# A change to a kernel

A Trainium2 kernel in Tile for eight cores. Each change is traced through the code before it is run; then its result is given, and at the end why.

## The inputs

From the reference program:

~~~python
kernel_name = 'mk_conv_preact_d1_conv_nchw384_r2_1af4f1'
_drawn_inputs = setup_float32
def setup_float32(seed: int=0):
    np.random.seed(seed)
    _w = jnp.asarray
    def _rec_inputs():
        import jax
        import jax.numpy as jnp
        _gk = jax.random.key(0)
        x = -0.0003483 + 1 * jax.random.normal(jax.random.fold_in(_gk, 1), (16, 192, 48, 48), jnp.float32)
        return x
    x = _rec_inputs()
    def _L0_conv_setup():
        import jax, jax.numpy as jnp
        import numpy as np
        EPS = 1e-12
        key = jax.random.key(0)
        k1, k2, k3 = jax.random.split(key, 3)
        b, c, H, W = (16, 192, 48, 48)
        heads = 8
        x = jax.random.normal(k1, (b, c, H, W), dtype=jnp.float32)
        w_qkv = jax.random.normal(k2, (c, 3 * c), dtype=jnp.float32) / np.sqrt(c)
        temperature = jnp.ones((1, heads, 1, 1), dtype=jnp.float32)
        w_out = jax.random.normal(k3, (c, c), dtype=jnp.float32) / np.sqrt(c)
        b_out = jnp.zeros((c,), dtype=jnp.float32)
        return {'x': x, 'w_qkv': w_qkv, 'temperature': temperature, 'w_out': w_out, 'b_out': b_out}
    _L0_conv_all = _L0_conv_setup()
    _L0_conv_in = {k: v for k, v in _L0_conv_all.items() if k in ('w_qkv', 'temperature', 'w_out', 'b_out')}
    del _L0_conv_all
    return {'x': x, 'L0_conv_w_qkv': _L0_conv_in['w_qkv'], 'L0_conv_temperature': _L0_conv_in['temperature'], 'L0_conv_w_out': _L0_conv_in['w_out'], 'L0_conv_b_out': _L0_conv_in['b_out']}
def setup_float32(seed=0):
    import zlib
    import numpy as np
    out = dict(_drawn_inputs(seed))
    spreads = {'L0_conv_temperature': (1.0, 0.2), 'L0_conv_b_out': (0.0, 0.1)}
    factors = {}
    for name, (base, spread) in spreads.items():
        noise = np.random.default_rng([zlib.crc32(name.encode()), seed]).standard_normal(out[name].shape)
        drawn = base * np.exp(spread * noise) if base else spread * noise
        out[name] = jnp.asarray(drawn.astype(out[name].dtype))
    for name, factor in factors.items():
        out[name] = (out[name] * factor).astype(out[name].dtype)
    return out
def setup_inputs():
    return {k: jnp.asarray(v).astype(jnp.bfloat16) for k, v in setup_float32(0).items()}
~~~

## The kernel

This version passes the check below.

~~~python
import numpy as np
import ml_dtypes
from concourse import mybir
from concourse import bass
from concourse.masks import make_identity
from concourse.libnrt import (
    PhysicalAddress,
    get_dma_mask_from_physical,
    logical_to_physical_core_id,
)
BF = mybir.dt.bfloat16
F32 = mybir.dt.float32
ALU = mybir.AluOpType
ACTF = mybir.ActivationFunctionType
ENG = mybir.EngineType
AX = mybir.AxisListType
PSUM = bass.MemoryType.PSUM
NB = 2
N = 2304
CH = 96
NBLK = N // 128
CUTS = ((0, 384, 896, 1408, 1856, N), (0, 768, 1536, 1920, N))
GROUPS = ((1,), (4, 5), (2, 3), (6, 7))
LSC = 2.0**24
BIG = 2.0**46
ROWK = float(np.sqrt(1.0 / (72.0 * N)))
def input_shard_spec():
    return {"x": (("core_a", "core_b", "hbm"), None, None, None)}
def _senders(arm):
    base = arm.logical - arm.logical % 8
    dst = logical_to_physical_core_id(base, arm.node_id_4)
    masks = {}
    for r in range(1, 8):
        src = logical_to_physical_core_id(base + r, arm.node_id_4)
        masks[r] = get_dma_mask_from_physical(src, dst)
    pa = PhysicalAddress.from_phys(dst, node_id=arm.node_id_4)
    return masks, dict(pid=pa.pnc, routing_id=pa.rid)
def _constants(nc):
    ident = np.eye(CH, dtype=np.float32)
    grp = np.arange(CH) // 6
    same = (grp[:, None] == grp[None, :]).astype(np.float32)
    f32 = np.concatenate([ident, same / (6.0 * N)], axis=1)
    hsel = (np.arange(CH)[None, :] // 24 == np.arange(4)[:, None]).astype(np.float32)
    b16 = np.zeros((CH, 5 * CH), np.float32)
    b16[:, 0:CH] = same
    b16[:, CH : 2 * CH] = same - 12.0 * ident
    b16[0, 2 * CH : 3 * CH] = 1.0
    b16[1:5, 2 * CH : 3 * CH] = hsel
    for t in range(2):
        b16[0, (3 + t) * CH : (4 + t) * CH] = -BIG
        b16[1:5, (3 + t) * CH : (4 + t) * CH] = BIG * hsel
    bf = lambda a: np.ascontiguousarray(a).astype(ml_dtypes.bfloat16)
    return (
        nc.inline_tensor(np.ascontiguousarray(f32), name="tab_f32"),
        nc.inline_tensor(bf(b16), name="tab_b16"),
    )
def kernel(tc, ins, outs):
    nc = tc.nc
    x, wqkv, temp = ins["x"], ins["L0_conv_w_qkv"], ins["L0_conv_temperature"]
    wout, bout = ins["L0_conv_w_out"], ins["L0_conv_b_out"]
    xv = x.rearrange("b (t p) h w -> b p t (h w)", t=2)
    ov = outs[0].rearrange("(r b) (t p) h w -> b p r t (h w)", b=NB, t=2)
    tab_f, tab_b = _constants(nc)
    with (
        tc.sbuf_pool(name="cst", bufs=1) as cst,
        tc.sbuf_pool(name="big", bufs=1) as big,
        tc.sbuf_pool(name="wk", bufs=2) as wk,
        tc.tile_pool(name="ps", bufs=2, space=PSUM) as ps,
    ):
        recv = []
        for b in range(NB):
            for p in range(len(CUTS[b]) - 1):
                w = CUTS[b][p + 1] - CUTS[b][p]
                recv.append([big.tile([CH, len(g), 2, w], BF, name=f"recv{b}_{p}_{g[0]}") for g in GROUPS])
        flat = [t for row in recv for t in row]
        identb = cst.tile([CH, CH], BF, name="identb")
        make_identity(nc, identb[:])
        xs = [big.tile([CH, 2, N], BF, name=f"x{b}") for b in range(NB)]
        for k, (a, e) in enumerate(
            ((0, 256), (256, 768), (768, 1280), (1280, 1792), (1792, N))
        ):
            (nc.scalar if k in (1, 3) else nc.sync).dma_start(
                out=xs[0][:, :, a:e], in_=xv[0, :, :, a:e]
            )
        nc.scalar.preload_act_table_set("natural_log_exp_and_others")
        tf = cst.tile([CH, 2 * CH], F32, name="tf")
        nc.sync.dma_start(out=tf[:], in_=tab_f[:])
        tb = cst.tile([CH, 5 * CH], BF, name="tb")
        nc.sync.dma_start(out=tb[:], in_=tab_b[:])
        wsb = cst.tile([CH, 2, 576], BF, name="wsb")
        nc.sync.dma_start(out=wsb[:], in_=wqkv.rearrange("(t p) j -> p t j", t=2))
        tmp = cst.tile([CH, 8], BF, name="tmp")
        bo = cst.tile([1, 192], BF, name="bo")
        with nc.allow_non_contiguous_dma(reason="eight values on every partition"):
            nc.scalar.dma_start(
                out=tmp[:], in_=temp.rearrange("a h c d -> a (h c d)").to_broadcast([CH, 8])
            )
        nc.scalar.dma_start(out=bo[:], in_=bout.rearrange("(a j) -> a j", a=1))
        wo = cst.tile([CH, 2, 192], BF, name="wo")
        nc.sync.dma_start(out=wo[:], in_=wout.rearrange("(t p) j -> p t j", t=2))
        for a, e in ((0, N // 2), (N // 2, N)):
            nc.sync.dma_start(out=xs[1][:, :, a:e], in_=xv[1, :, :, a:e])
        pid = nc.sync.partition_id()
        identf = tf[:, 0:CH]
        bd = tf[:, CH : 2 * CH]
        rowc = tb[:, 0 : 2 * CH].rearrange("p (k c) -> p k c", k=2)
        warm = cst.tile([128, 256], BF, name="warm")
        nc.vector.memset(warm[:], 0.0)
        xts = []
        for b in range(NB):
            xt = big.tile([128, NBLK, 193], BF, name=f"xt{b}")
            nc.vector.memset(xt[:, :, 192:193], 1.0)
            xts.append(xt)
        ones = cst.tile([CH, CH], BF, name="ones")
        nc.gpsimd.memset(ones[:], 1.0)
        epsc = cst.tile([CH, 3], F32, name="epsc")
        nc.gpsimd.memset(epsc[:, 0:1], 1e-5)
        nc.gpsimd.memset(epsc[:, 1:2], float(np.log(2.0) * 12))
        nc.gpsimd.memset(epsc[:, 2:3], 2.0**-63)
        res = [
            [
                big.tile([CH, 2, CUTS[b][p + 1] - CUTS[b][p]], BF, name=f"res{b}_{p}")
                for p in range(len(CUTS[b]) - 1)
            ]
            for b in range(NB)
        ]
        wvt = cst.tile([CH, 2, 192], BF, name="wvt")
        wkt = cst.tile([CH, 2, 192], BF, name="wkt")
        for i in range(2):
            nc.gpsimd.tensor_tensor(
                wkt[:, i].rearrange("p (h d) -> p h d", h=8),
                wsb[:, i, 192:384].rearrange("p (h d) -> p h d", h=8),
                tmp[:].rearrange("p (h a) -> p h a", a=1).to_broadcast([CH, 8, 24]),
                ALU.mult,
            )
        ga, gb = [None, None], [None, None]
        class Unit:
            def __init__(self, b, k, m):
                self.b, self.k, self.m = b, k, m
            def tr(self, tag="py"):
                self.pt = ps.tile([128, 2, 2, CH], BF, name="pt", tag=tag, bufs=2)
                for j in range(self.m):
                    for t in range(2):
                        nc.tensor.transpose(
                            self.pt[:, j, t, :],
                            xs[self.b][:, t, (self.k + j) * 128 : (self.k + j + 1) * 128],
                            identb[:],
                        )
            def ev(self, eng):
                dst = xts[self.b][:, self.k : self.k + self.m, 0:192]
                src = self.pt[:, 0 : self.m].rearrange("p m t c -> p m (t c)")
                if eng == "v":
                    nc.vector.tensor_copy(dst, src)
                else:
                    nc.scalar.copy(dst, src)
            def mm(self):
                b, xt = self.b, xts[self.b]
                if self.k == 0:
                    ga[b] = ps.tile([CH, 193], F32, name="ga", tag="ga", bufs=1)
                    gb[b] = ps.tile([CH, 193], F32, name="gb", tag="gb", bufs=1)
                for j in range(self.k, self.k + self.m):
                    sp = j == NBLK - 1
                    nc.tensor.matmul(
                        ga[b][:], lhsT=xt[:, j, 0:CH], rhs=xt[:, j], start=j == 0, stop=sp,
                        skip_group_check=True,
                    )
                    nc.tensor.matmul(
                        gb[b][:, CH:193], lhsT=xt[:, j, CH:192], rhs=xt[:, j, CH:193],
                        start=j == 0, stop=sp, skip_group_check=True,
                    )
        units = [[Unit(b, 2 * u, 2) for u in range(NBLK // 2)] for b in range(NB)]
        def dummy(k, w=128):
            wp = ps.tile([128, 256], F32, name="wp", tag="t", bufs=2)
            for _ in range(k):
                nc.tensor.matmul(
                    wp[:, 0:w], lhsT=warm[:, 0:128], rhs=warm[:, 0:w], start=True, stop=True
                )
        def pv_tr():
            pv[0] = ps.tile([CH, 2, 2, CH], BF, name="pv", tag="py", bufs=2)
            for t in range(2):
                for ct in range(2):
                    nc.tensor.transpose(
                        pv[0][:, t, ct, :],
                        wsb[:, ct, 384 + CH * t : 384 + CH * (t + 1)],
                        identb[:],
                    )
        def pv_ev():
            nc.vector.tensor_copy(wvt[:].rearrange("p t (c k) -> p t c k", c=2), pv[0][:])
        pv = [None]
        def chain(b, at):
            a, bb = ga[b], gb[b]
            sb = wk.tile([CH, 2], BF, name="sb")
            st = wk.tile([CH, 2, 2], F32, name="st")
            junk = wk.tile([CH, CH], BF, name="junk")
            raw = wk.tile([CH, CH], F32, name="raw")
            nc.scalar.copy(sb[:, 1:2], bb[:, 192:193])
            nc.vector.tensor_copy(st[:, 0, 0:1], a[:, 192:193])
            nc.vector.scalar_tensor_tensor(
                junk[:], a[:, 0:CH], 1.0, identf, ALU.mult, ALU.mult, accum_out=st[:, 1, 0:1]
            )
            nc.scalar.copy(raw[:], a[:, CH:192])
            nc.scalar.copy(sb[:, 0:1], a[:, 192:193])
            nc.vector.tensor_copy(st[:, 0, 1:2], bb[:, 192:193])
            nc.vector.scalar_tensor_tensor(
                junk[:], bb[:, CH:192], 1.0, identf, ALU.mult, ALU.mult, accum_out=st[:, 1, 1:2]
            )
            at("stats")
            rp = ps.tile([1, 2, 2, CH], F32, name="rp", tag="sm", bufs=2)
            for t in range(2):
                nc.tensor.matmul(
                    rp[:, :, t, :], lhsT=sb[:, t : t + 1], rhs=rowc, start=True, stop=True,
                    skip_group_check=True,
                )
            nc.tensor.matmul(
                bb[:, 0:CH], lhsT=raw[:], rhs=identf, start=False, stop=False,
                skip_group_check=True,
            )
            so = ps.tile([CH, 2, 2], F32, name="so", tag="sm", bufs=2)
            nc.tensor.matmul(so[:], lhsT=bd, rhs=st[:], start=True, stop=True)
            rw = wk.tile([1, 2, 2, CH], BF, name="rw")
            nc.scalar.activation(rw[:], rp[:], ACTF.Copy, scale=ROWK)
            at("so")
            dv = wk.tile([CH, 2], F32, name="dv")
            mq = wk.tile([CH, 2], F32, name="mq")
            nm = wk.tile([CH, 2], BF, name="nm")
            for t in range(2):
                nc.vector.tensor_scalar(
                    mq[:, t : t + 1], so[:, 0, t : t + 1], so[:, 0, t : t + 1],
                    so[:, 1, t : t + 1], ALU.mult, ALU.subtract,
                )
            nc.vector.tensor_scalar(nm[:], so[:, 0, :], -1.0, None, ALU.mult)
            nc.scalar.activation(dv[:], mq[:], ACTF.Ln, scale=-1.0, bias=epsc[:, 0:1])
            nc.scalar.activation(dv[:], dv[:], ACTF.Exp, scale=-0.5)
            at("var")
            for k in range(2):
                ra, rb = rw[:, k], rw[:, 1 - k]
                nc.tensor.matmul(
                    a[:, 0:192], lhsT=ra[:, 0], rhs=rb.rearrange("p t c -> p (t c)"),
                    start=False, stop=k == 1, skip_group_check=True,
                )
                nc.tensor.matmul(
                    bb[:, 0:192], lhsT=ra[:, 1], rhs=rb.rearrange("p t c -> p (t c)"),
                    start=False, stop=k == 1, skip_group_check=True,
                )
            gs = wk.tile([CH, 2, 192], BF, name="gs")
            nc.vector.tensor_scalar(gs[:, 0], a[:, 0:192], dv[:, 0:1], None, ALU.mult)
            nc.scalar.mul(gs[:, 1], bb[:, 0:192], dv[:, 1:2])
            dw = wk.tile([CH, 2, 384], BF, name="dw")
            dk = wk.tile([CH, 2, 192], BF, name="dk")
            for i in (1, 0):
                nc.vector.tensor_scalar(
                    dw[:, i], wsb[:, i, 0:384], dv[:, i : i + 1], None, ALU.mult
                )
                nc.scalar.mul(dk[:, i], wkt[:, i], dv[:, i : i + 1])
            at("gs")
            tk = ps.tile([CH, 2, 192], F32, name="tk", tag="t", bufs=2)
            tp = ps.tile([CH, 2, 192], F32, name="tp", tag="t", bufs=2)
            for dst, c in ((tk, 192), (tp, 0)):
                for i in range(2):
                    for j in range(2):
                        nc.tensor.matmul(
                            dst[:, i], lhsT=gs[:, j, CH * i : CH * (i + 1)],
                            rhs=wsb[:, j, c : c + 192], start=j == 0, stop=j == 1,
                            skip_group_check=True,
                        )
            sp = ps.tile([CH, 386], F32, name="sp", tag="sm", bufs=2)
            nc.tensor.matmul(
                sp[:, 0:192], lhsT=tb[0:5, 2 * CH : 3 * CH], rhs=tb[0:5, 3 * CH : 5 * CH],
                start=True, stop=False, skip_group_check=True,
            )
            at("T")
            tq = wk.tile([CH, 2, 192], BF, name="tq")
            prk = wk.tile([CH, 2, 192], BF, name="prk")
            prq = wk.tile([CH, 2, 192], BF, name="prq")
            nc.vector.tensor_tensor(prk[:], tk[:], dw[:, :, 192:384], ALU.mult)
            for i in range(2):
                nc.scalar.copy(tq[:, i], tp[:, i])
                nc.vector.tensor_tensor(prq[:, i], tq[:, i], dw[:, i, 0:192], ALU.mult)
            at("pr")
            for i in range(2):
                for t in range(2):
                    nc.tensor.matmul(
                        sp[:, 384 + t : 385 + t],
                        lhsT=prk[:, i, CH * t : CH * (t + 1)], rhs=ones[:, 0:1],
                        start=False, stop=False, skip_group_check=True,
                    )
            for i in range(2):
                for t in range(2):
                    nc.tensor.matmul(
                        sp[:, CH * t : CH * (t + 1)],
                        lhsT=dk[:, i, CH * t : CH * (t + 1)],
                        rhs=tq[:, i, CH * t : CH * (t + 1)],
                        start=False, stop=False, skip_group_check=True,
                    )
            for i in range(2):
                nc.tensor.matmul(
                    sp[:, 192:384], lhsT=ones[:], rhs=prq[:, i],
                    start=False, stop=i == 1, skip_group_check=True,
                )
            at("norm")
            nr = wk.tile([CH, 194], F32, name="nr")
            nc.scalar.activation(nr[:], sp[:, 192:386], ACTF.Ln, scale=LSC, bias=epsc[:, 2:3])
            nc.scalar.activation(nr[:], nr[:], ACTF.Exp, scale=-0.5, bias=epsc[:, 1:2])
            nrk = wk.tile([CH, 2], F32, name="nrk")
            lo = wk.tile([CH, 2, CH], F32, name="lo")
            lj = wk.tile([CH, 2, CH], F32, name="lj")
            ng = wk.tile([CH, 2], F32, name="ng")
            ex = wk.tile([CH, 2, CH], BF, name="ex")
            sm = wk.tile([CH, 2], F32, name="smx")
            aa = wk.tile([CH, 2, CH], BF, name="aa")
            at("rn")
            nc.vector.scalar_tensor_tensor(
                lo[:].rearrange("p t c -> p (t c)"), nr[:, 0:192], 1e12, sp[:, 0:192],
                ALU.min, ALU.mult,
            )
            nc.vector.tensor_scalar(nrk[:], nr[:, 192:194], 1e12, -1.0, ALU.min, ALU.mult)
            for t in range(2):
                nc.vector.tensor_scalar(
                    lj[:, t], lo[:, t], nrk[:, t : t + 1], None, ALU.mult, ALU.min,
                    accum_out=ng[:, t : t + 1],
                )
                nc.scalar.activation(
                    ex[:, t], lj[:, t], ACTF.Exp, scale=-1.0,
                    bias=ng[:, t : t + 1], accum_out=sm[:, t : t + 1],
                )
            at("exp")
            for t in range(2):
                nc.vector.reciprocal(sm[:, t : t + 1], sm[:, t : t + 1])
                nc.vector.tensor_scalar(aa[:, t], ex[:, t], sm[:, t : t + 1], None, ALU.mult)
            at("aa")
            ct = wk.tile([CH, 2, 192], BF, name="ct")
            ms = wk.tile([CH, 2, 192], BF, name="ms")
            cps = [ps.tile([CH, 192], F32, name="cp", tag="sm", bufs=2) for _ in range(2)]
            mps = [ps.tile([CH, 192], F32, name="mp", tag="t", bufs=2) for _ in range(2)]
            for t in range(2):
                nc.tensor.matmul(cps[t][:], lhsT=aa[:, t], rhs=wvt[:, t], start=True, stop=True)
                nc.scalar.copy(ct[:, t], cps[t][:])
            at("ct")
            for t in range(2):
                for i in range(2):
                    nc.tensor.matmul(
                        mps[i][:], lhsT=ct[:, t, CH * i : CH * (i + 1)], rhs=wo[:, t],
                        start=t == 0, stop=t == 1, skip_group_check=True,
                    )
            ys = first(b)
            at("mp")
            nc.vector.tensor_scalar(ms[:, 0], mps[0][:], dv[:, 0:1], None, ALU.mult)
            nc.scalar.mul(ms[:, 1], mps[1][:], dv[:, 1:2])
            at("ms")
            bp = ps.tile([CH, 2], F32, name="bp", tag="sm", bufs=2)
            for t in range(2):
                nc.tensor.matmul(
                    bp[:, t : t + 1], lhsT=bo[:, CH * t : CH * (t + 1)], rhs=ones[0:1, 0:1],
                    start=t == 0, stop=False, skip_group_check=True,
                )
            bias = wk.tile([CH, 2], F32, name="bias")
            outp[b] = (ms, bias)
            part(b, ys, 0, 0)
            for i in range(2):
                for t in range(2):
                    nc.tensor.matmul(
                        bp[:, t : t + 1], lhsT=ms[:, i, CH * t : CH * (t + 1)],
                        rhs=nm[:, i : i + 1], start=False, stop=i == 1, skip_group_check=True,
                    )
            part(b, ys, 0, 1)
            part(b, ys, 1, 0)
            part(b, ys, 1, 1)
            nc.vector.tensor_copy(bias[:], bp[:])
            evac(b, 0, 0, ys, False)
        outp = [None, None]
        def span(b, p, c):
            w = CUTS[b][p + 1] - CUTS[b][p]
            n = -(-w // 512)
            w //= n
            lo = CUTS[b][p] + c * w
            return n, w, lo, lo + w
        def part(b, ys, t, i, p=0, c=0, start=None, stop=None):
            n, w, lo, hi = span(b, p, c)
            nc.tensor.matmul(
                ys[t][:, 0:w], lhsT=outp[b][0][:, i, CH * t : CH * (t + 1)],
                rhs=xs[b][:, i, lo:hi], start=(i == 0 and t == 0) if start is None else start,
                stop=i == 1,
            )
        def first(b):
            n, w, lo, hi = span(b, 0, 0)
            ys = [
                ps.tile([CH, 512], F32, name="y", tag=("py", "sm")[t], bufs=2) for t in range(2)
            ]
            nc.tensor.matmul(
                ys[1][:, 0:w], lhsT=identb[:], rhs=xs[b][:, 1, lo:hi], start=True, stop=False
            )
            return ys
        def evac(b, p, c, ys, add, stage=None):
            n, w, lo, hi = span(b, p, c)
            bias = outp[b][1]
            dst = res[b][p][:, :, c * w : (c + 1) * w]
            if stage in (None, 1):
                nc.vector.scalar_tensor_tensor(
                    dst[:, 0], ys[0][:, 0:w], bias[:, 0:1], xs[b][:, 0, lo:hi], ALU.add, ALU.add
                )
            if stage in (None, 2):
                nc.scalar.activation(dst[:, 1], ys[1][:, 0:w], ACTF.Identity, bias=bias[:, 1:2])
            if stage in (None, 3):
                if add:
                    nc.vector.tensor_tensor(dst[:, 1], dst[:, 1], xs[b][:, 1, lo:hi], ALU.add)
                if c == n - 1:
                    send(b, p)
        def apply(b, p, c):
            ys = []
            for t in range(2):
                ys.append(ps.tile([CH, 512], F32, name="y", tag=("py", "t")[t], bufs=2))
                for i in range(2):
                    part(b, ys, t, i, p, c, i == 0)
            evac(b, p, c, ys, True)
        def send(b, p):
            s = b * (len(CUTS[0]) - 1) + p
            for arm in tc.SwitchCoreId([ENG.Pool], n=256):
                masks, to = _senders(arm)
                r = arm.logical % 8
                if r:
                    g = next(k for k, q in enumerate(GROUPS) if r in q)
                    cc.remote_dma(
                        recv[s][g][:, r - GROUPS[g][0]], res[b][p][:],
                        remote_sem=cc.sems[len(GROUPS) * s + g], dma_engine_mask=masks[r], **to,
                    )
                elif s == 0:
                    cc.wait_entry_barrier(synchronizes=[])
        def collect(b, p, g):
            s = b * (len(CUTS[0]) - 1) + p
            for arm in tc.SwitchCoreId([ENG.Pool], n=256):
                masks, to = _senders(arm)
                if arm.logical % 8 == 0:
                    cc.wait_inc(
                        cc.sems[len(GROUPS) * s + g],
                        sum(bin(masks[q]).count("1") for q in GROUPS[g]),
                        acquire=[recv[s][g][:]],
                    )
            lo, hi = CUTS[b][p], CUTS[b][p + 1]
            for k, r in enumerate(GROUPS[g]):
                nc.sync.dma_start(
                    out=ov[b][:, r, :, lo:hi], in_=recv[s][g][:, k], cond=(pid == 0)
                )
        def own(b, p):
            lo, hi = CUTS[b][p], CUTS[b][p + 1]
            nc.sync.dma_start(out=ov[b][:, 0, :, lo:hi], in_=res[b][p][:], cond=(pid == 0))
        U = units[1]
        hooks0 = {
            "stats": lambda: (U[0].tr(), dummy(6), U[0].ev("a")),
            "so": lambda: (U[1].tr(), dummy(2), pv_tr()),
            "var": lambda: (U[1].ev("v"), pv_ev()),
            "gs": lambda: (dummy(8), U[2].tr()),
            "T": lambda: U[0].mm(),
            "pr": lambda: U[2].ev("a"),
            "norm": lambda: (
                U[3].tr("t"), U[4].tr("t"), U[1].mm(), U[5].tr(), U[2].mm(),
                U[3].ev("v"), U[4].ev("v"),
            ),
            "rn": lambda: (U[5].ev("a"), U[3].mm(), U[6].tr(), U[4].mm(), U[5].mm()),
            "exp": lambda: (U[6].ev("v"), U[7].tr(), U[6].mm()),
            "aa": lambda: U[7].ev("v"),
            "ct": lambda: U[8].tr(),
            "mp": lambda: U[7].mm(),
            "ms": lambda: U[8].ev("v"),
        }
        keep = {}
        def late(p, stage):
            if stage == 0:
                ys = keep[p] = [
                    ps.tile([CH, 512], F32, name="y", tag=("py", "t")[t], bufs=2) for t in range(2)
                ]
                for t in range(2):
                    for i in range(2):
                        part(0, ys, t, i, p, 0, i == 0)
            else:
                evac(0, p, 0, keep[p], True, stage)
        hooks1 = {
            "stats": lambda: dummy(12),
            "so": lambda: dummy(10),
            "gs": lambda: dummy(10),
            "T": lambda: dummy(8),
            "norm": lambda: (late(3, 0), late(4, 0), late(3, 1)),
            "rn": lambda: late(3, 2),
            "exp": lambda: late(3, 3),
            "aa": lambda: (late(4, 2), late(4, 1), late(4, 3)),
            "ct": lambda: dummy(4),
            "mp": lambda: dummy(6),
        }
        with tc.collective(
            replica_groups=[list(range(8))], shared_outs=[t[:] for t in flat],
            sems=len(GROUPS) * len(recv),
        ) as cc:
            with tc.manual_schedule(engines={ENG.PE, ENG.DVE, ENG.Activation, ENG.Pool, ENG.SP}):
                dummy(9, 256)
                live = []
                for k, u in enumerate(units[0]):
                    u.tr(("py", "sm")[k % 2])
                    u.ev("v")
                    if k == 0:
                        dummy(3)
                    live.append(u)
                    if len(live) > 2:
                        live.pop(0).mm()
                for u in live:
                    u.mm()
                chain(0, lambda k: hooks0.get(k, lambda: None)())
                apply(0, 1, 0)
                U[8].mm()
                apply(0, 2, 0)
                chain(1, lambda k: hooks1.get(k, lambda: None)())
                for p, c in ((0, 1), (1, 0), (1, 1), (2, 0), (3, 0)):
                    apply(1, p, c)
                for b, seq in (
                    (0, "O0 A0 O1 B0 A1 O2 C0 D0 A2 B1 B2 C1 D1 C2 D2 O3 A3 B3 O4 A4 B4 C3 D3"),
                    (1, "O0 A0"),
                    (0, "C4 D4"),
                    (1, "O1 A1 B0 C0 D0 O2 A2 B1 O3 A3 C1 D1 B2 B3 C2 D2 C3 D3"),
                ):
                    for k, p in ((e[0], int(e[1])) for e in seq.split()):
                        if k == "O":
                            own(b, p)
                        else:
                            collect(b, p, "ABCD".index(k))
~~~

## The check

Each version is built for the chip and then run in the instruction-level simulator with its race detector on. The run must end, and the outputs must be finite and agree with the reference within bounds. A version can fail by a data race, a semaphore race, a deadlock, NaN or inf, wrong values, a read of memory that it has not written, or a refusal by the build. The simulator fills memory that was never written with NaN and refuses most reads of bytes that still belong to an earlier tile. Tile gives a tile its slot at its first write; tiles of one tag take their slots in the order in which the code first writes them, while other ready work may be reordered; a deadlock over slots is found when the kernel is built. The race detector takes semaphore waits and drains, with what follows from them, as order. Queue order serves between TensorE's matmuls and transposes, except in the row-tile case below; on another engine it does not order a compute instruction's write after an earlier compute instruction's read, whatever the distance. It also counts as data races, when nothing orders them, two engines on one PSUM bank and 32-partition quadrant, reads included; two matmuls from different row tiles of one tiling mode into one bank and quadrant; and two Pool instructions in which different Q7 cores both read or both write the same 16 partitions, the cores being counted from each operand's start partition. A wait on an engine's compute instruction covers its earlier compute instructions. Most reads of SBUF or PSUM bytes last written under another tensor's name are refused, padding included.

## Change 1, to the kernel above

~~~diff
--- before.py
+++ after.py
@@ -20,10 +20,12 @@
 CH = 96
 NBLK = N // 128
 CUTS = ((0, 384, 896, 1408, 1856, N), (0, 768, 1536, 1920, N))
+PIECES = ((0, 256), (256, 768), (768, 1280), (1280, 1792), (1792, N))
+SQP = (1, 2)
 GROUPS = ((1,), (4, 5), (2, 3), (6, 7))
 LSC = 2.0**24
 BIG = 2.0**46
-ROWK = float(np.sqrt(1.0 / (72.0 * N)))
+ROWK = float(np.sqrt(N / 72.0))
 def input_shard_spec():
     return {"x": (("core_a", "core_b", "hbm"), None, None, None)}
 def _senders(arm):
@@ -39,7 +41,7 @@
     ident = np.eye(CH, dtype=np.float32)
     grp = np.arange(CH) // 6
     same = (grp[:, None] == grp[None, :]).astype(np.float32)
-    f32 = np.concatenate([ident, same / (6.0 * N)], axis=1)
+    f32 = np.concatenate([ident, same / 6.0], axis=1)
     hsel = (np.arange(CH)[None, :] // 24 == np.arange(4)[:, None]).astype(np.float32)
     b16 = np.zeros((CH, 5 * CH), np.float32)
     b16[:, 0:CH] = same
@@ -76,12 +78,8 @@
         identb = cst.tile([CH, CH], BF, name="identb")
         make_identity(nc, identb[:])
         xs = [big.tile([CH, 2, N], BF, name=f"x{b}") for b in range(NB)]
-        for k, (a, e) in enumerate(
-            ((0, 256), (256, 768), (768, 1280), (1280, 1792), (1792, N))
-        ):
-            (nc.scalar if k in (1, 3) else nc.sync).dma_start(
-                out=xs[0][:, :, a:e], in_=xv[0, :, :, a:e]
-            )
+        for a, e in PIECES:
+            nc.sync.dma_start(out=xs[0][:, :, a:e], in_=xv[0, :, :, a:e])
         nc.scalar.preload_act_table_set("natural_log_exp_and_others")
         tf = cst.tile([CH, 2 * CH], F32, name="tf")
         nc.sync.dma_start(out=tf[:], in_=tab_f[:])
@@ -190,33 +188,49 @@
         def chain(b, at):
             a, bb = ga[b], gb[b]
             sb = wk.tile([CH, 2], BF, name="sb")
-            st = wk.tile([CH, 2, 2], F32, name="st")
-            junk = wk.tile([CH, CH], BF, name="junk")
+            mv = wk.tile([CH, 2, 2], F32, name="mv")
+            m2 = wk.tile([CH, 2], F32, name="m2")
             raw = wk.tile([CH, CH], F32, name="raw")
-            nc.scalar.copy(sb[:, 1:2], bb[:, 192:193])
-            nc.vector.tensor_copy(st[:, 0, 0:1], a[:, 192:193])
-            nc.vector.scalar_tensor_tensor(
-                junk[:], a[:, 0:CH], 1.0, identf, ALU.mult, ALU.mult, accum_out=st[:, 1, 0:1]
-            )
-            nc.scalar.copy(raw[:], a[:, CH:192])
-            nc.scalar.copy(sb[:, 0:1], a[:, 192:193])
-            nc.vector.tensor_copy(st[:, 0, 1:2], bb[:, 192:193])
-            nc.vector.scalar_tensor_tensor(
-                junk[:], bb[:, CH:192], 1.0, identf, ALU.mult, ALU.mult, accum_out=st[:, 1, 1:2]
-            )
+            if b == 0:
+                for t in range(2):
+                    nc.vector.bn_aggr(mv[:, :, t], bns[:, t, : 30 - 6 * t])
+                nc.vector.tensor_tensor(m2[:], mv[:, 0], mv[:, 0], ALU.mult)
+                nc.vector.tensor_copy(sb[:], mv[:, 0])
+                nc.scalar.copy(raw[:], a[:, CH:192])
+            else:
+                junk = wk.tile([CH, CH], BF, name="junk")
+                nc.scalar.mul(sb[:, 1:2], bb[:, 192:193], 1.0 / N)
+                nc.vector.tensor_scalar(mv[:, 0, 0:1], a[:, 192:193], 1.0 / N, None, ALU.mult)
+                nc.vector.scalar_tensor_tensor(
+                    junk[:], a[:, 0:CH], 1.0 / N, identf, ALU.mult, ALU.mult,
+                    accum_out=mv[:, 1, 0:1],
+                )
+                nc.scalar.copy(raw[:], a[:, CH:192])
+                nc.scalar.mul(sb[:, 0:1], a[:, 192:193], 1.0 / N)
+                nc.vector.tensor_scalar(mv[:, 0, 1:2], bb[:, 192:193], 1.0 / N, None, ALU.mult)
+                nc.vector.scalar_tensor_tensor(
+                    junk[:], bb[:, CH:192], 1.0 / N, identf, ALU.mult, ALU.mult,
+                    accum_out=mv[:, 1, 1:2],
+                )
             at("stats")
             rp = ps.tile([1, 2, 2, CH], F32, name="rp", tag="sm", bufs=2)
             for t in range(2):
                 nc.tensor.matmul(
                     rp[:, :, t, :], lhsT=sb[:, t : t + 1], rhs=rowc, start=True, stop=True,
                     skip_group_check=True,
+                )
+            so = ps.tile([CH, 2, 2], F32, name="so", tag="sm", bufs=2)
+            nc.tensor.matmul(
+                so[:], lhsT=bd, rhs=mv[:], start=True, stop=b == 1, skip_group_check=True
+            )
+            if b == 0:
+                nc.tensor.matmul(
+                    so[:, 1], lhsT=bd, rhs=m2[:], start=False, stop=True, skip_group_check=True
                 )
             nc.tensor.matmul(
                 bb[:, 0:CH], lhsT=raw[:], rhs=identf, start=False, stop=False,
                 skip_group_check=True,
             )
-            so = ps.tile([CH, 2, 2], F32, name="so", tag="sm", bufs=2)
-            nc.tensor.matmul(so[:], lhsT=bd, rhs=st[:], start=True, stop=True)
             rw = wk.tile([1, 2, 2, CH], BF, name="rw")
             nc.scalar.activation(rw[:], rp[:], ACTF.Copy, scale=ROWK)
             at("so")
@@ -243,15 +257,17 @@
                     start=False, stop=k == 1, skip_group_check=True,
                 )
             gs = wk.tile([CH, 2, 192], BF, name="gs")
-            nc.vector.tensor_scalar(gs[:, 0], a[:, 0:192], dv[:, 0:1], None, ALU.mult)
-            nc.scalar.mul(gs[:, 1], bb[:, 0:192], dv[:, 1:2])
+            nc.vector.tensor_copy(gs[:, 0], a[:, 0:192])
+            nc.scalar.copy(gs[:, 1], bb[:, 0:192])
             dw = wk.tile([CH, 2, 384], BF, name="dw")
             dk = wk.tile([CH, 2, 192], BF, name="dk")
-            for i in (1, 0):
+            for c in (192, 0):
                 nc.vector.tensor_scalar(
-                    dw[:, i], wsb[:, i, 0:384], dv[:, i : i + 1], None, ALU.mult
-                )
-                nc.scalar.mul(dk[:, i], wkt[:, i], dv[:, i : i + 1])
+                    dw[:, 0, c : c + 192], wsb[:, 0, c : c + 192], dv[:, 0:1], None, ALU.mult
+                )
+                nc.scalar.mul(dw[:, 1, c : c + 192], wsb[:, 1, c : c + 192], dv[:, 1:2])
+            nc.vector.tensor_scalar(dk[:, 0], wkt[:, 0], dv[:, 0:1], None, ALU.mult)
+            nc.scalar.mul(dk[:, 1], wkt[:, 1], dv[:, 1:2])
             at("gs")
             tk = ps.tile([CH, 2, 192], F32, name="tk", tag="t", bufs=2)
             tp = ps.tile([CH, 2, 192], F32, name="tp", tag="t", bufs=2)
@@ -260,7 +276,7 @@
                     for j in range(2):
                         nc.tensor.matmul(
                             dst[:, i], lhsT=gs[:, j, CH * i : CH * (i + 1)],
-                            rhs=wsb[:, j, c : c + 192], start=j == 0, stop=j == 1,
+                            rhs=dw[:, j, c : c + 192], start=j == 0, stop=j == 1,
                             skip_group_check=True,
                         )
             sp = ps.tile([CH, 386], F32, name="sp", tag="sm", bufs=2)
@@ -367,6 +383,33 @@
             part(b, ys, 1, 1)
             nc.vector.tensor_copy(bias[:], bp[:])
             evac(b, 0, 0, ys, False)
+        bns = cst.tile([CH, 2, 30], F32, name="bns")
+        sq = cst.tile([CH, 2, len(SQP)], F32, name="sq")
+        sqt = cst.tile([CH, len(SQP)], F32, name="sqt")
+        nc.gpsimd.memset(bns[:, 1, 18:24], 512.0)
+        def squares(p):
+            lo, hi = PIECES[p]
+            k = SQP.index(p)
+            nc.scalar.activation(
+                res[0][1][:, 1, 0 : hi - lo], xs[0][:, 1, lo:hi], ACTF.Square, accum_out=sq[:, 1, k : k + 1]
+            )
+        def moments(p):
+            lo, hi = PIECES[p]
+            nc.vector.bn_stats(bns[:, 0, 6 * p : 6 * p + 6], xs[0][:, 0, lo:hi])
+            if p in SQP:
+                k = SQP.index(p)
+                nc.vector.tensor_scalar(
+                    res[0][2][:, 1, 0 : hi - lo], xs[0][:, 1, lo:hi], 1.0, None, ALU.mult, ALU.add,
+                    accum_out=sq[:, 0, k : k + 1],
+                )
+            else:
+                k = 6 * (p if p == 0 else p - len(SQP))
+                nc.vector.bn_stats(bns[:, 1, k : k + 6], xs[0][:, 1, lo:hi])
+            if p == 3:
+                tri = bns[:, 1, 18:24].rearrange("p (k e) -> p k e", e=3)
+                nc.vector.tensor_scalar(tri[:, :, 1], sq[:, 0], 1.0 / 512, None, ALU.mult)
+                nc.vector.tensor_tensor(sqt[:], sq[:, 0], tri[:, :, 1], ALU.mult)
+                nc.vector.tensor_tensor(tri[:, :, 2], sq[:, 1], sqt[:], ALU.subtract)
         outp = [None, None]
         def span(b, p, c):
             w = CUTS[b][p + 1] - CUTS[b][p]
@@ -492,9 +535,13 @@
             with tc.manual_schedule(engines={ENG.PE, ENG.DVE, ENG.Activation, ENG.Pool, ENG.SP}):
                 dummy(9, 256)
                 live = []
+                for p in range(len(PIECES)):
+                    moments(p)
                 for k, u in enumerate(units[0]):
                     u.tr(("py", "sm")[k % 2])
-                    u.ev("v")
+                    u.ev("a")
+                    if k in (2, 4):
+                        squares(k // 2)
                     if k == 0:
                         dummy(3)
                     live.append(u)
~~~

### Trace

1. The hunks, in order.
 - Constants: adds `PIECES` and `SQP = (1, 2)`; `ROWK` becomes sqrt(N/72).
 - `_constants`: the `bd` half of `tab_f32` loses its 1/N.
 - Loads: the five loads of `xs[0]` all go to the sync queue.
 - `chain`, first part: `st` becomes `mv`, `m2` is new, `junk` exists only for b == 1. For b == 0 the moments come from `bns` by `bn_aggr`. `so` (tag "sm") is now written before the transpose of `raw`, and takes a second matmul for b == 0.
 - `chain`, second part: `gs` is unscaled; `dw` and `dk` are split between Vector and Scalar; the T matmuls take `dw` as rhs.
 - New `bns`, `sq`, `sqt` in `cst`, a Pool memset of `bns[:, 1, 18:24]`, and the functions `squares` and `moments`. These use `res[0][1]` and `res[0][2]` as scratch.
 - Schedule: `moments(p)` for all p ahead of the unit loop; evacuation by "a"; `squares(k // 2)` at k = 2 and 4.

2. Scales. Before, `sb` held sums S = N·m and ROWK² = 1/(72N), so the product was N·m²/72. Now `sb` holds m and ROWK² = N/72, giving the same N·m²/72. `bd` had 1/(6N) on sums and now has 1/6 on means. For b == 1 `mv[:, 1]` is E[x²] through the factor `1.0 / N`. For b == 0 `mv[:, 1]` is the variance, and `so[:, 1], lhsT=bd, rhs=m2[:], start=False` adds the averaged m², which makes E[x²]. The first `so` matmul set the bits of those columns with its start, so the second adds. The transpose into `bb[:, 0:CH]` is in another tile and bank. The scales agree.

3. The T product. Before, tk = Σ_c (dv[c]·G[c,c'])·w[c]; now it is Σ_c G[c,c']·(dv[c]·w[c]). `dw[:, 0]` and `dw[:, 1]` are each written for c = 192 and 0, so all 384 columns exist before the T matmuls, and `prk`/`prq` read the same values as before. `dk` covers both halves. This closes on equal algebra.

4. Loads. The pieces cover 0..2304 and each has a distinct destination range, so a single issuing queue changes no bytes. Which engine issues a load does not alter the wait for its completion. No fault.

5. Layout of `bns`. For t = 0, p = 0..4 writes columns 0..29, and `bn_aggr` reads `: 30`. For t = 1, p = 0 gives k = 0; p = 3 gives 6·(3−2) = 6; p = 4 gives 12; columns 18..23 come from the memset and `tri`. `bn_aggr` reads `: 24`. The two triples of `tri` have count 512, a mean at element 1 from `sq[:, 0] / 512`, and a sum of squared deviations at element 2 from Σx² − (Σx)·mean. The total count for t = 1 is 256 + 512 + 512 + 512 + 512 = 2304. The layout is consistent, provided that the producers of `sq` come first.

6. Operands of the new instructions. `sq`, `bns` and `sqt` are F32, so the accumulator outputs are not low precision. The new Vector inputs of `moments` are SBUF and start at partition 0, so no two inputs start in different quadrants. Pool touches only SBUF. The scratch `res[0][1]` and `res[0][2]` have widths 896−384 = 512 and 1408−896 = 512, and pieces 1 and 2 are 512 wide. The Trainium skill does not say what `bn_stats` accepts for a length; 256 and 512 are the lengths used. Nothing printed makes a refusal here.

7. Who writes `sq`? It is `[CH, 2, 2]`. Row 0 is written on Vector: `accum_out=sq[:, 0, k : k + 1]` in `moments(1)` (k = 0) and `moments(2)` (k = 1). Row 1 is written only in `squares`, on Scalar: `accum_out=sq[:, 1, k : k + 1]`. No memset covers row 1. The reader is in `moments(3)`: `nc.vector.tensor_tensor(tri[:, :, 2], sq[:, 1], sqt[:], ALU.subtract)`.
 Question: does `squares` come before that read?

8. The schedule by hand. The code first runs `for p in range(len(PIECES)): moments(p)`:
 - p = 0: two `bn_stats`.
 - p = 1: `bn_stats`, then `sq[:, 0, 0]`.
 - p = 2: `bn_stats`, then `sq[:, 0, 1]`.
 - p = 3: two `bn_stats`, then `tri[:, :, 1]`, `sqt`, then the read of `sq[:, 1]`.
 - p = 4: two `bn_stats`.
 
 Only then does the unit loop begin: k = 0 and 1 call no squares, k = 2 calls `squares(1)`, k = 4 calls `squares(2)`. Both writes of `sq[:, 1]` are therefore traced after the read.

9. Could the framework still order the writes ahead of the read? Dependencies are formed from each tile's access history as instructions are traced. At the read, the only writes in the history of `sq` are the two of row 0. The later `squares` writes can only be held behind the read, as writes after a read. Vector and Scalar are both in `manual_schedule`, so no reordering helps either. Could Vector merely happen to be slow? The write-after-read edge makes the Scalar instruction wait for the Vector read, so the wrong order is enforced rather than raced.

10. What do the bytes hold? `sq` sits in `cst` with bufs=1, and no earlier instruction writes its row 1. Its slot was taken at the write of row 0, so the slot exists and the build has no slot cycle. Row 1 was never written, so the read meets the simulator's NaN fill. If let through, that reaches `tri[:, :, 2]`, then `bn_aggr` for t = 1, `mv`, `so`, `dv` and all outputs of batch 0.

11. Is anything met sooner? Waits: `squares` waits for Vector's `moments(3)`, which waits only for piece 3 of `xs[0]` and the Pool memset, so there is no cycle. The evacuations on Scalar wait for transposes in "py"/"sm", each released in turn. Later writers of `res[0][1]` and `res[0][2]` come through `evac`, and the scratch writes are ordered before them by tile history. `junk` for b == 1 is written on Vector only and never read. PSUM reads by Scalar and Vector of `a` and `bb` are on tracked tiles.

12. Weighing. The algebra, the layout and the slots close. One fault stands and is certain on every schedule: `moments(3)` reads `sq[:, 1]` before either `squares` writes it. The forecast is a read of never-written memory early in the run; NaN further on is its consequence and the nearest alternative label.

Verdict before the run: it reads memory that it has not written, or goes out of bounds (chance of passing: 4 in 100).

### Result

The version read memory that it had not written, or went out of bounds.

~~~text
concourse.bass_interp.WorkerFailure: Worker process crashed during simulation: 1 (exit code 1), 2 (exit code 1), 3 (exit code 1), 4 (exit code 1), 5 (exit code 1), 7 (exit code 1), 8 (exit code 1)
Worker 1 raised RuntimeError: Attempt to read data for sbuf tensor sq_197 (id: 68) accessed memory that's uninitialized
(The other workers' errors are in this exception's `raised`, and on stderr.)
~~~

## Trying a fix

Steps 7 to 10 found it: Worker 1's uninitialized tensor `sq_197` (id 68) is `sq`, whose row 1 `moments(3)` reads before `squares` runs. The `if p == 3:` block must be traced after `squares(2)`, yet before `chain(0, ...)` aggregates `bns`.

~~~diff
--- before.py
+++ after.py
@@ -406,5 +406,5 @@
                 k = 6 * (p if p == 0 else p - len(SQP))
                 nc.vector.bn_stats(bns[:, 1, k : k + 6], xs[0][:, 1, lo:hi])
-            if p == 3:
+        def combine():
                 tri = bns[:, 1, 18:24].rearrange("p (k e) -> p k e", e=3)
                 nc.vector.tensor_scalar(tri[:, :, 1], sq[:, 0], 1.0 / 512, None, ALU.mult)
@@ -550,4 +550,5 @@
                 for u in live:
                     u.mm()
+                combine()
                 chain(0, lambda k: hooks0.get(k, lambda: None)())
                 apply(0, 1, 0)
~~~

Both columns of each row of `sq` are now written before `combine` reads them, and the triples in `bns` are complete before `bn_aggr`. Vector waits for Scalar's squares, whose own inputs are loads and earlier Vector work, so no cycle arises. No tile or slot is added. What remains is what the first fault hid: the triple layout of `bn_stats`, the reordered `so` matmuls and the rounding of the unscaled `gs`. Chance of passing: 88 in 100.

The patched version passed the check.

The run confirms that the read of `sq[:, 1]` finds written bytes and that the outputs agree with the reference; the patched version was not run on a chip. The patch cures the fault and gives up no part of the change. A call of `combine()` straight after `squares(2)` in the unit loop should serve too. The forecast's "earlier Vector work" is false: `squares` reads `xs[0]` alone, which only loads write.

## Why change 1 failed

Bytes must be written before a Vector instruction reads them, and Tile orders a read only behind the writes traced before it. The rule comes from the access history in the code and from the simulator's refusal of unwritten memory.

Before the change no such join existed: `chain` itself wrote every element of `st` on Vector, from `a` and `bb`, ahead of the `so` matmul that read it.

A chip would be harmed as well (not run): the subtraction would take whatever bytes lay there, and the variance of batch 0 would be wrong in its second half of channels (t = 1).

The trace in hindsight. Steps 7 and 8 decided it, and the order and columns they count are right.

Step 11 is false where it says `moments(3)` "waits only for piece 3 of `xs[0]` and the Pool memset". It also reads `sq[:, 0]`, which `moments(1)` and `moments(2)` write from pieces 1 and 2, and it stands behind `moments(0)` on Vector, so pieces 0 to 2 must land too. Its finding of no cycle is unaffected, since those are loads.

The patched version, which moves only the joining block behind the unit loop, passes the check. That settles the doubt in step 6 about lengths 256 and 512 for `bn_stats`, and bears out the layout in step 5 within the check's bounds.

To carry over. When a call reads a tile that other calls fill in parts, on one engine or on several, list the writer of every element that it reads, and check that each writing call stands before the reading call in the unrolled schedule.
